# A change to a kernel

A Trainium2 kernel in Tile. Each change is traced through the code before it is run; then its result is given, and at the end why.

## The inputs

From the reference program:

~~~python
kernel_name = 'mk_adj_resnorm_d2_adj_512_c753b2'
def setup_inputs(seed: int = 0):
    np.random.seed(seed)
    _w = jnp.asarray
    def _rec_inputs():
        import jax
        import jax.numpy as jnp
        _gk = jax.random.key(seed)
        x = 7.22e-05 + 1 * jax.random.normal(jax.random.fold_in(_gk, 1), (128, 128, 512), jnp.float32)
        _w = (1.0 + jnp.arange(128, dtype=jnp.float32)) ** -0.5
        _w = _w / _w.mean()
        _pij = jnp.clip(0.03125 * _w[:, None] * _w[None, :], 0.0, 1.0)
        _a = jax.random.uniform(jax.random.fold_in(_gk, 2), (128, 128, 128)) < _pij
        adj = _a.astype(jnp.int32)
        return x, adj
    x, adj = _rec_inputs()
    def _L0_gnn_setup():
        import jax, jax.numpy as jnp
        import numpy as np
        EMBED_DIM = 512
        N_HEADS = 8
        HEAD_DIM = EMBED_DIM // N_HEADS
        NEG_INF = -1000000000.0
        key = jax.random.key(seed)
        ks = jax.random.split(key, 10)
        bs, n_agents = (64, 256)
        inputs = jax.random.normal(ks[0], (bs, n_agents, EMBED_DIM), dtype=jnp.float32)
        adj = jax.random.randint(ks[1], (bs, n_agents, n_agents), 0, 2, dtype=jnp.int32)
        s = 1.0 / np.sqrt(EMBED_DIM)
        Wq = jax.random.normal(ks[2], (EMBED_DIM, EMBED_DIM), dtype=jnp.float32) * s
        Wk = jax.random.normal(ks[3], (EMBED_DIM, EMBED_DIM), dtype=jnp.float32) * s
        Wv = jax.random.normal(ks[4], (EMBED_DIM, EMBED_DIM), dtype=jnp.float32) * s
        Wo = jax.random.normal(ks[5], (EMBED_DIM, EMBED_DIM), dtype=jnp.float32) * s
        bq = jnp.zeros((EMBED_DIM,), jnp.float32)
        bk = jnp.zeros((EMBED_DIM,), jnp.float32)
        bv = jnp.zeros((EMBED_DIM,), jnp.float32)
        bo = jnp.zeros((EMBED_DIM,), jnp.float32)
        return {'inputs': inputs, 'adj': adj, 'Wq': Wq, 'bq': bq, 'Wk': Wk, 'bk': bk, 'Wv': Wv, 'bv': bv, 'Wo': Wo, 'bo': bo}
    _L0_gnn_all = _L0_gnn_setup()
    _L0_gnn_in = {k: v for k, v in _L0_gnn_all.items() if k in ('Wq', 'bq', 'Wk', 'bk', 'Wv', 'bv', 'Wo', 'bo', )}
    del _L0_gnn_all
    def _L1_gnn_setup():
        import jax, jax.numpy as jnp
        import numpy as np
        ALPHA = 0.2
        def _leaky(x):
            return jnp.where(x >= 0, x, ALPHA * x)
        key = jax.random.key(seed)
        k1, k2, k3, k4 = jax.random.split(key, 4)
        B, N, F_in, F_out = (4, 2048, 512, 512)
        h = jax.random.normal(k1, (B, N, F_in), dtype=jnp.float32)
        W = jax.random.normal(k2, (F_in, F_out), dtype=jnp.float32) * 0.05
        a = jax.random.normal(k3, (2 * F_out, 1), dtype=jnp.float32) * 0.05
        adj = jax.random.randint(k4, (B, N, N), 0, 2, dtype=jnp.int32)
        return {'h': h, 'W': W, 'a': a, 'adj': adj}
    _L1_gnn_all = _L1_gnn_setup()
    _L1_gnn_in = {k: v for k, v in _L1_gnn_all.items() if k in ('W', 'a', )}
    del _L1_gnn_all
    return {
        "x": x,
        "adj": adj,
        "L0_gnn_Wq": _L0_gnn_in["Wq"],
        "L0_gnn_bq": _L0_gnn_in["bq"],
        "L0_gnn_Wk": _L0_gnn_in["Wk"],
        "L0_gnn_bk": _L0_gnn_in["bk"],
        "L0_gnn_Wv": _L0_gnn_in["Wv"],
        "L0_gnn_bv": _L0_gnn_in["bv"],
        "L0_gnn_Wo": _L0_gnn_in["Wo"],
        "L0_gnn_bo": _L0_gnn_in["bo"],
        "L1_gnn_W": _L1_gnn_in["W"],
        "L1_gnn_a": _L1_gnn_in["a"],
    }
~~~

## The kernel

This version passes the check below.

~~~python
from contextlib import ExitStack
import concourse.bass as bass
import concourse.tile as tile
from concourse import mybir
from concourse.masks import make_identity
from concourse._compat import with_exitstack
F32 = mybir.dt.float32
BF16 = mybir.dt.bfloat16
I32 = mybir.dt.int32
AF = mybir.ActivationFunctionType
ALU = mybir.AluOpType
AX = mybir.AxisListType
PSUM = bass.MemoryType.PSUM
H = 8
GROUP = 4
CHORES = 2
EPS = 1e-5
ALPHA = 0.2
BIG = -1e30
@with_exitstack
def kernel_body(
    ctx: ExitStack,
    tc: tile.TileContext,
    x: bass.AP,
    adj: bass.AP,
    Wq: bass.AP,
    bq: bass.AP,
    Wk: bass.AP,
    bk: bass.AP,
    Wv: bass.AP,
    bv: bass.AP,
    Wo: bass.AP,
    bo: bass.AP,
    W1: bass.AP,
    a1: bass.AP,
    out: bass.AP,
):
    nc = tc.nc
    B, P, D = x.shape
    assert P == 128 and B % GROUP == 0 and D == 4 * P
    NC = D // P
    HD = D // H
    HALF = D // 2
    QSCALE = 1.0 / float(HD) ** 0.5
    const = ctx.enter_context(tc.tile_pool(name="const", bufs=1))
    big = ctx.enter_context(tc.tile_pool(name="big", bufs=2))
    work = ctx.enter_context(tc.tile_pool(name="work", bufs=1))
    small = ctx.enter_context(tc.tile_pool(name="small", bufs=3))
    dram = ctx.enter_context(tc.tile_pool(name="dram", bufs=3, space=bass.MemoryType.DRAM))
    ps_mm = ctx.enter_context(tc.tile_pool(name="ps_mm", bufs=5, space=PSUM))
    ps_st = ctx.enter_context(tc.tile_pool(name="ps_st", bufs=1, space=PSUM))
    def psum(name):
        return ps_mm.tile([P, D], F32, name=name, tag="mm")
    ident = const.tile([P, P], F32, name="ident")
    make_identity(nc, ident)
    mhalf = const.tile([P, 1], F32, name="mhalf")
    nc.gpsimd.memset(mhalf, -0.5)
    b_rows = small.tile([2 * NC, P], F32, name="b_rows", tag="e", bufs=1)
    b_cols = const.tile([P, 2, NC], F32, name="b_cols")
    def turn_biases():
        p_b = psum("p_b")
        nc.tensor.transpose(p_b[:, : 2 * NC], b_rows, ident[: 2 * NC, : 2 * NC])
        nc.vector.tensor_scalar_mul(b_cols[:, 0, :], p_b[:, :NC], QSCALE)
        nc.vector.tensor_copy(b_cols[:, 1, :], p_b[:, NC : 2 * NC])
    def load_blocks(w, columns, queue, spread_rows=True):
        for o, t in enumerate(columns):
            if spread_rows:
                rows = w.rearrange("(q k c i) (o f) -> o q i k c f", q=4, k=2, c=2, o=2)
                for q in range(4):
                    queue.dma_start(t[32 * q : 32 * q + 32, :, :, :HALF], rows[o, q])
            else:
                rows = w.rearrange("(k c p) (o f) -> o k p c f", k=2, c=2, o=2)
                for k in range(2):
                    queue.dma_start(t[:, k, :, :HALF], rows[o, k])
    PLACE = (0, 1, 3, 6, 2, 5, 4)
    def right_blocks(t):
        return [
            lambda: nc.vector.tensor_sub(t[2], t[2], t[0]),
            lambda: nc.vector.tensor_sub(t[5], t[3], t[2]),
            lambda: nc.vector.tensor_sub(t[4], t[5], t[0]),
            lambda: nc.vector.tensor_sub(t[6], t[1], t[5]),
        ]
    def places(w):
        return [w[:, n] for n in range(7)]
    def columns(w):
        return w[:, 0:2], w[:, 2:4]
    wq = const.tile([P, 7, 2, HALF], F32, name="wq")
    wk = const.tile([P, 7, 2, HALF], F32, name="wk")
    wo = const.tile([P, 7, 2, HALF], F32, name="wo")
    w1 = const.tile([P, 7, 2, HALF + 1], F32, name="w1")
    wv = dram.tile([7, P, 2, HALF], F32, name="wv", bufs=1)
    bias_rows = const.tile([96, D], BF16, name="bias_rows")
    nc.gpsimd.memset(bias_rows, 0.0)
    ones = const.tile([96, P], BF16, name="ones")
    nc.gpsimd.memset(ones, 1.0)
    def load_wv():
        tiles = [big.tile([P, 2, 2, HALF], F32, name="wv_t", tag="v", bufs=3) for _ in range(3)]
        tiles.append(work.tile([P, 2, 2, HALF], F32, name="wv_t", tag="paT"))
        t = [tiles[n // 2][:, n % 2] for n in range(7)]
        load_blocks(Wv, tiles[:2], nc.sync)
        def write(n):
            return lambda: nc.sync.dma_start(wv[n], t[PLACE[n]])
        ops = right_blocks(t)
        return [write(0)] + ops + [write(n) for n in (4, 5, 1, 6, 3, 2)]
    def load_bias():
        bo_b = work.tile([P, D], F32, name="bo_b", tag="y")
        nc.sync.dma_start(bo_b, bo.partition_broadcast(P))
        ops = [lambda: nc.vector.tensor_sub(bo_b[:, HALF:], bo_b[:, HALF:], bo_b[:, :HALF])]
        def part(n):
            def split():
                row = slice(32 * n, 32 * n + 1)
                part = work.tile([P, D], BF16, name="b_part", tag="z")
                nc.vector.tensor_copy(part, bo_b)
                nc.vector.tensor_copy(bias_rows[row, :], part[row, :])
                nc.vector.tensor_sub(bo_b, bo_b, part)
            return split
        return ops + [part(n) for n in range(3)]
    def load_w1():
        load_blocks(W1, columns(w1), nc.sync)
        a_b = work.tile([P, 2, D], F32, name="a_b", tag="x1T")
        nc.sync.dma_start(
            a_b.rearrange("p s f -> p (s f)"),
            a1.rearrange("f o -> (f o)").partition_broadcast(P),
        )
        sums = small.tile([P, 2, 2, 2, 2], F32, name="wa", bufs=1)
        def dots(k, o, c):
            def run():
                for s in range(2):
                    scr = work.tile([P, HALF], F32, name="wa_scr", tag="y")
                    nc.vector.scalar_tensor_tensor(
                        scr,
                        w1[:, 2 * o + k, c, :HALF],
                        1.0,
                        a_b[:, s, o * HALF : (o + 1) * HALF],
                        op0=ALU.mult,
                        op1=ALU.mult,
                        accum_out=sums[:, s, k, o, c : c + 1],
                    )
            return run
        def last_column(k, o):
            def run():
                for c in range(2):
                    nc.vector.tensor_add(
                        w1[:, 2 * o + k, c, HALF:],
                        sums[:, o, k, 0, c : c + 1],
                        sums[:, o, k, 1, c : c + 1],
                    )
            return run
        every = [(k, o) for k in range(2) for o in range(2)]
        ops = [dots(k, o, c) for k, o in every for c in range(2)]
        return ops + [last_column(k, o) for k, o in every] + right_blocks(places(w1))
    X, XT, XS, Q, K, V, MF, PA, OT, X1T, X1, WH, ATT = ({} for _ in range(13))
    def spread(src):
        z = work.tile([P, 4, P], F32, name="xz", bufs=3)
        block = src.rearrange("(a i) (q e) -> q i a e", i=32, q=4)
        for q in range(4):
            nc.sync.dma_start(z[32 * q : 32 * q + 32], block[q])
        return z
    def transpose_blocks(dst, z):
        nc.vector.transpose(
            dst.rearrange("p c (a i) -> p a c i", i=32),
            z.rearrange("p a (c i) -> p a c i", i=32),
        )
    def load_x(b):
        X[b] = spread(x[b])
    def load_residual(b):
        X1[b] = work.tile([P, D], F32, name="x1", bufs=7)
        nc.sync.dma_start(X1[b], x[b])
    def transpose_x(b):
        g, j = divmod(b, GROUP)
        if j == 0:
            XT[g] = big.tile([P, NC, GROUP * P], F32, name="xT")
        transpose_blocks(XT[g][:, :, j * P : (j + 1) * P], X.pop(b))
    def sum_x(g):
        sums = big.tile([P, 3, 2, 2 * P], F32, name="xS")
        XS[g] = left_blocks(XT[g], sums)
    def load_pair(pair, tag):
        z = work.tile([P, 2, 4, P], F32, name="xz2", tag=tag)
        block = x[2 * pair : 2 * pair + 2].rearrange("b (a i) (q e) -> q i (b a) e", i=32, q=4)
        for q in range(4):
            nc.sync.dma_start(
                z[32 * q : 32 * q + 32].rearrange("p b a e -> p (b a) e"), block[q]
            )
        return z
    def left_blocks(xT, sums):
        xt = xT.rearrange("p (i c) (h t) -> p i h c t", i=2, h=2)
        a11, a12, a21, a22 = (xt[:, i, h] for h in range(2) for i in range(2))
        nc.gpsimd.tensor_add(sums[:, 0], a21, a22)
        nc.gpsimd.tensor_sub(sums[:, 1], sums[:, 0], a11)
        nc.gpsimd.tensor_sub(sums[:, 2], a11, a21)
        nc.gpsimd.tensor_sub(a21, a12, sums[:, 1])
        return (a11, a12, a21, a22, sums[:, 0], sums[:, 1], sums[:, 2])
    def strassen(bank, multiply, read, add):
        p, t = {}, {}
        def p1():
            p["y"] = bank("y")
            multiply(p["y"], 0, True)
            t[0] = read("t0", p["y"], 0)
        def p5():
            p["w"] = bank("w")
            multiply(p["w"], 4, True)
        def p6():
            multiply(p["y"], 5, False)
            t[2] = read("t2", p["y"], 1)
        def p2():
            p["x"] = bank("x")
            multiply(p["x"], 1, True)
            add(0, 0, p["x"], t[0])
        def p7():
            multiply(p["y"], 6, False)
            t[3] = read("t3", p["y"], 1)
            add(1, 1, p["w"], t[3])
        def p4():
            multiply(p["y"], 3, False)
            add(1, 0, p["y"], None)
        def p3():
            multiply(p["w"], 2, False)
            add(0, 1, p["w"], t[2])
        return [p1, p5, p6, p2, p7, p4, p3]
    def copy_out(dst, p, o, bias):
        if bias is None:
            nc.scalar.copy(dst, p)
            return
        for m in range(2):
            col = bias[:, 2 * o + m : 2 * o + m + 1]
            nc.scalar.activation(dst[:, m, :], p[:, m, :], AF.Identity, bias=col)
    def group_product(g, turn, weight, out, transposed_out, bias=None):
        def bank(role):
            tag = "abc"[("ywx".index(role) - turn) % 3]
            return ps_st.tile([P, 2, 2 * P], F32, name=f"st_{role}", tag=tag)
        def multiply(p, n, start):
            w, xs = weight(n), XS[g][n]
            for m in range(2):
                cols = slice(m * P, (m + 1) * P)
                for kc in range(2):
                    lhs, rhs = xs[:, kc, cols], w[:, kc, :]
                    if transposed_out:
                        lhs, rhs = w[:, kc, cols], xs[:, kc, :]
                    nc.tensor.matmul(
                        p[:, m, :],
                        lhs,
                        rhs,
                        start=start and m == 0 and kc == 0,
                        stop=True,
                        skip_group_check=True,
                    )
        def read(name, p, o):
            t = work.tile([P, 2, 2 * P], F32, name=f"st_{name}")
            copy_out(t, p, o, bias)
            return t
        def add(h, o, p, t):
            if t is None:
                copy_out(out(h, o), p, o, bias)
            else:
                nc.vector.tensor_add(out(h, o), p, t)
        return strassen(bank, multiply, read, add)
    def products(g):
        for h in range(2):
            Q[g, h] = big.tile([P, NC, HALF], F32, name="qT", bufs=4)
            K[g, h] = big.tile([P, NC, HALF], F32, name="kT", bufs=3)
            V[g, h] = big.tile([P, 2, D], F32, name="v", bufs=3)
        def features_first(dst):
            return lambda h, o: dst[g, h][:, 2 * o : 2 * o + 2, :]
        def tokens_first(dst):
            return lambda h, o: dst[g, h][:, :, o * HALF : (o + 1) * HALF]
        ring, todo = {}, [0, 4, 5, 1, 6, 3, 2]
        def fetch():
            if todo:
                n = todo.pop(0)
                ring[n] = work.tile([P, 2, HALF], F32, name="wv_n", bufs=3)
                nc.sync.dma_start(ring[n], wv[n])
        def fetched(n):
            fetch()
            return ring.pop(n)
        chains = [
            group_product(g, 3 * g, lambda n: wq[:, PLACE[n]], features_first(Q), True, b_cols[:, 0, :]),
            group_product(g, 3 * g + 1, lambda n: wk[:, PLACE[n]], features_first(K), True),
            group_product(g, 3 * g + 2, fetched, tokens_first(V), False),
        ]
        fetch_first = chains[1][0]
        def with_fetch():
            fetch_first()
            fetch()
            fetch()
        chains[1][0] = with_fetch
        order = [chains[0][n] for n in ((0, 3, 1, 2, 4) if g == 0 else range(5))]
        for n in range(2):
            order += [chains[n + 1][0], chains[n][6], chains[n][5]]
            order += chains[n + 1][1:5]
        return order + chains[2][5:]
    def pair_product(xs, w, add, bias=None):
        width = w.shape[-1]
        def multiply(p, n, start):
            if start and bias is not None and n in (0, 4):
                cols = slice(0, HALF) if n == 0 else slice(HALF, D)
                nc.tensor.matmul(
                    p[:, :width], ones, bias[:, cols], start=True, stop=True, skip_group_check=True
                )
                start = False
            for kc in range(2):
                nc.tensor.matmul(
                    p[:, :width],
                    xs[n][:, kc, :],
                    w[:, PLACE[n], kc, :],
                    start=start and kc == 0,
                    stop=True,
                    skip_group_check=True,
                )
        def read_out(name, p, o):
            t = work.tile([P, HALF + 1], F32, name=f"pr_{name}")
            nc.scalar.copy(t[:, :width], p[:, :width])
            return t[:, :width]
        return strassen(
            lambda role: psum(f"p_{role}"),
            multiply,
            read_out,
            lambda h, o, p, t: add(h, o, p[:, :width], t),
        )
    def load_mask(b):
        MF[b] = small.tile([P, P], I32, name="adj", bufs=2)
        nc.sync.dma_start(MF[b], adj[b])
    def mask_float(b):
        a = MF[b]
        MF[b] = small.tile([P, P], F32, name="mf", bufs=9)
        nc.scalar.copy(MF[b], a)
    def mask(b):
        nc.vector.tensor_scalar(MF[b], MF[b], 0.0, BIG, ALU.is_le, ALU.mult)
    class Softmax:
        def __init__(self, b):
            self.b = b
            q, k = (a[b // GROUP, b % GROUP // 2] for a in (Q, K))
            cols = slice(b % 2 * P, (b % 2 + 1) * P)
            self.lg = [psum(f"lg{r}").rearrange("p (c k) -> p c k", c=NC) for r in range(2)]
            for c in range(NC):
                for r in range(2):
                    rows = slice(r * HD, (r + 1) * HD)
                    nc.tensor.matmul(
                        self.lg[r][:, c, :], q[rows, c, cols], k[rows, c, cols], start=True, stop=True
                    )
        def maxima(self):
            self.pa = work.tile([P, 4, H, 32], F32, name="pa")
            by_head = self.pa.rearrange("p b h k -> p h b k")
            mf = MF[self.b].rearrange("p (b k) -> p b k", b=4)
            for r in range(2):
                nc.vector.tensor_add(
                    by_head[:, r * NC : (r + 1) * NC],
                    self.lg[r].rearrange("p c (b k) -> p c b k", b=4),
                    mf.unsqueeze(1).to_broadcast([P, NC, 4, 32]),
                )
            self.nmax = small.tile([P, H], F32, name="nmax")
            nc.vector.tensor_reduce(self.nmax, by_head, AX.XY, ALU.max, negate=True)
            self.sums = small.tile([P, H], F32, name="sums")
            self.rs = small.tile([P, H], F32, name="rs")
        def exp(self, *heads):
            for h in heads:
                nc.scalar.activation(
                    self.pa[:, :, h, :],
                    self.pa[:, :, h, :],
                    AF.Exp,
                    bias=self.nmax[:, h : h + 1],
                    accum_out=self.sums[:, h : h + 1],
                )
        def reciprocals(self, half):
            heads = slice(half * NC, (half + 1) * NC)
            nc.vector.reciprocal(self.rs[:, heads], self.sums[:, heads])
        def divide(self, *heads):
            for h in heads:
                nc.scalar.activation(
                    self.pa[:, :, h, :], self.pa[:, :, h, :], AF.Copy, scale=self.rs[:, h : h + 1]
                )
        def spread(self):
            d = dram.tile([P, 4, H * 32], F32, name="pa_dram")
            nc.sync.dma_start(d, self.pa.rearrange("p b h k -> p b (h k)"))
            self.paz = work.tile([P, 4, H * 32], F32, name="paz")
            block = d.rearrange("(a i) b e -> b i a e", i=32)
            for k in range(4):
                nc.sync.dma_start(self.paz[32 * k : 32 * k + 32], block[k])
        def transpose(self):
            self.paT = work.tile([P, H, P], F32, name="paT")
            nc.vector.transpose(
                self.paT.rearrange("p h (a i) -> p a h i", i=32),
                self.paz.rearrange("p a (h k) -> p a h k", k=32),
            )
    def attend(sm):
        b = sm.b
        v = V[b // GROUP, b % GROUP // 2][:, b % 2, :]
        p = psum("p_oT").rearrange("p (c q) -> p c q", c=NC)
        for c in range(NC):
            for r in range(2):
                h = 2 * c + r
                nc.tensor.matmul(
                    p[r * HD : (r + 1) * HD, c, :],
                    v[:, h * HD : (h + 1) * HD],
                    sm.paT[:, r * NC + c, :],
                    start=True,
                    stop=True,
                )
        pair, h = divmod(b, 2)
        def copy():
            if h == 0:
                OT[pair] = work.tile([P, NC, 2 * P], F32, name="oT")
            for c in range(NC):
                nc.scalar.activation(
                    OT[pair][:, c, h * P : (h + 1) * P],
                    p[:, c, :],
                    AF.Identity,
                    bias=b_cols[:, 1, c : c + 1],
                )
            if h == 1:
                sums = work.tile([P, 3, 2, P], F32, name="oS")
                OT[pair] = left_blocks(OT[pair], sums)
        return copy
    def norm_stats(src):
        st = small.tile([P, 6], F32, name="st")
        nc.vector.bn_stats(st, src)
        mv = small.tile([P, 2], F32, name="mv")
        nc.vector.bn_aggr(mv, st)
        with tc.high_priority(offset=400):
            ve = small.tile([P, 1], F32, name="ve")
            nc.gpsimd.tensor_scalar_add(ve, mv[:, 1:2], EPS)
            rstd = small.tile([P, 1], F32, name="rstd")
            nc.gpsimd.tensor_tensor(rstd, ve, mhalf, ALU.pow)
        return mv[:, 0:1], rstd
    def normalize(dst, stats):
        nc.vector.tensor_scalar(dst, dst, stats[0], stats[1], ALU.subtract, ALU.mult)
    def project_o(pair):
        y = {}
        def residual(b, o, src):
            dst = X1[b][:, o * HALF : (o + 1) * HALF] if o is not None else X1[b]
            nc.vector.scalar_tensor_tensor(dst, src, 0.0, dst, op0=ALU.max, op1=ALU.add)
        stats, d = {}, {}
        def store(h):
            b = 2 * pair + h
            normalize(X1[b], stats[h])
            d[h] = dram.tile([P, D], F32, name="x1_dram")
            nc.sync.dma_start(d[h], X1[b])
        def spread_both():
            store(0)
            for h in (1, 0):
                X[2 * pair + h, 1] = spread(d[h])
        def add(h, o, p, t):
            b = 2 * pair + h
            if h == 0:
                if o == 0:
                    y[0] = work.tile([P, D], F32, name="y")
                nc.vector.tensor_add(y[0][:, o * HALF : (o + 1) * HALF], p, t)
                if o == 1:
                    residual(b, None, y[0])
                    stats[0] = norm_stats(X1[b])
                    store(1)
                    later.append(spread_both)
            elif o == 1:
                nc.vector.tensor_add(t, p, t)
                residual(b, 1, t)
            else:
                residual(b, 0, p)
                stats[1] = norm_stats(X1[b])
        return pair_product(OT.pop(pair), wo, add, bias_rows)
    def transpose_x1(b):
        pair, h = divmod(b, 2)
        if h == 0:
            X1T[pair] = work.tile([P, NC, 2 * P], F32, name="x1T")
        transpose_blocks(X1T[pair][:, :, h * P : (h + 1) * P], X.pop((b, 1)))
        if h == 1:
            sums = work.tile([P, 3, 2, P], F32, name="x1S")
            X1T[pair] = left_blocks(X1T[pair], sums)
    def project_w(pair):
        for h in range(2):
            WH[2 * pair + h] = work.tile([P, 2, HALF + 1], F32, name="wh", bufs=4)
        def add(h, o, p, t):
            dst = WH[2 * pair + h][:, o, :]
            if t is None:
                nc.scalar.copy(dst, p)
            else:
                nc.vector.tensor_add(dst, p, t)
        return pair_product(X1T.pop(pair), w1, add)
    class EdgeSoftmax:
        def __init__(self, b):
            self.b = b
            s = WH[b][:, :, HALF : HALF + 1]
            self.p = psum("p_e").rearrange("p (c k) -> p c k", c=NC)
            nc.tensor.transpose(self.p[:, 0, :], s[:, 0, :].to_broadcast([P, P]), ident)
            nc.tensor.transpose(self.p[:, 1, :], MF.pop(b), ident)
            self.e = small.tile([P, P], F32, name="e", bufs=1)
            nc.scalar.activation(self.e, self.p[:, 0, :], AF.Identity, bias=s[:, 1, :])
        def maxima(self):
            e = self.e
            nc.vector.scalar_tensor_tensor(e, e, ALPHA, e, op0=ALU.mult, op1=ALU.max)
            self.att = small.tile([P, P], F32, name="att", bufs=2)
            nc.vector.tensor_add(self.att, self.p[:, 1, :], e)
            self.nmax = small.tile([P, 1], F32, name="nmax1")
            nc.vector.tensor_reduce(self.nmax, self.att, AX.X, ALU.max, negate=True)
        def exp(self):
            self.total = small.tile([P, 1], F32, name="total")
            nc.scalar.activation(self.att, self.att, AF.Exp, bias=self.nmax, accum_out=self.total)
        def divide(self):
            rt = small.tile([P, 1], F32, name="rt")
            nc.vector.reciprocal(rt, self.total)
            nc.vector.tensor_scalar(self.att, self.att, rt, None, ALU.mult)
    class Finish:
        def __init__(self, edge):
            self.b = edge.b
            p = psum("p_h")
            wh = WH.pop(self.b)[:, :, :HALF]
            nc.tensor.matmul(
                p.rearrange("p (o f) -> p o f", o=2), edge.att, wh, start=True, stop=True
            )
            self.z = work.tile([P, D], F32, name="z")
            nc.scalar.copy(self.z, p)
        def residual(self):
            z = self.z
            nc.vector.scalar_tensor_tensor(z, z, ALPHA, z, op0=ALU.mult, op1=ALU.max)
            nc.vector.tensor_add(z, z, X1.pop(self.b))
        def stats(self):
            self.st = norm_stats(self.z)
        def store(self):
            normalize(self.z, self.st)
            nc.sync.dma_start(out[self.b], self.z)
    def on(b):
        return 0 <= b < B
    engines = {
        mybir.EngineType.PE,
        mybir.EngineType.DVE,
        mybir.EngineType.Activation,
        mybir.EngineType.SP,
        mybir.EngineType.Pool,
    }
    ctx.enter_context(tc.manual_schedule(engines=engines))
    class Nothing:
        def __getattr__(self, name):
            return lambda *args: None
    none = Nothing()
    group_steps = []
    later = []
    chores = []
    sm = fin = none
    x_turns = [(), (7, 8), (8,), (8,)]
    xz = load_pair(0, "pa")
    load_blocks(Wq, columns(wq), nc.scalar)
    nc.scalar.dma_start(b_rows[:NC, :], bq.rearrange("(c p) -> c p", p=P))
    nc.scalar.dma_start(b_rows[NC:, :], bv.rearrange("(c p) -> c p", p=P))
    xz2 = load_pair(1, "paz")
    load_blocks(Wk, columns(wk), nc.sync)
    XT[0] = big.tile([P, NC, GROUP * P], F32, name="xT")
    def transpose_pair(pair, z):
        nc.vector.transpose(
            XT[0][:, :, 2 * pair * P : 2 * (pair + 1) * P].rearrange(
                "p c (b i) -> p b c i", i=32
            ),
            z.rearrange("p b a (c i) -> p (b a) c i", i=32),
        )
    def scale(n):
        nc.vector.tensor_scalar_mul(wq[:, n], wq[:, n], QSCALE)
    wq_sums = right_blocks(places(wq))
    scale(0)
    transpose_pair(0, xz)
    scale(1)
    transpose_pair(1, xz2)
    sum_x(0)
    scale(2)
    wq_sums[0]()
    scale(3)
    for op in wq_sums[1:]:
        op()
    turn_biases()
    load_x(4)
    load_x(5)
    chores += right_blocks(places(wk)) + load_wv()
    for t in range(-3, B + 9):
        pair_steps = []
        if t % GROUP == 1 and on(t + 3):
            group_steps = products((t + 3) // GROUP)
        if t % 2 == 1 and on(t - 3):
            pair_steps = project_o((t - 3) // 2)
        if t % 2 == 0 and on(t - 6):
            pair_steps = project_w((t - 6) // 2)
        def group(n=1):
            for _ in range(min(n, len(group_steps))):
                group_steps.pop(0)()
            for _ in range(min(CHORES, len(chores))):
                chores.pop(0)()
        def pair(n=1):
            for _ in range(min(n, len(pair_steps))):
                pair_steps.pop(0)()
        if on(t + 1):
            load_mask(t + 1)
        if t == -2:
            load_blocks(Wo, columns(wo), nc.sync, spread_rows=False)
            more_chores = right_blocks(places(wo)) + load_bias()
        if t == -1:
            chores += more_chores
            more_chores = load_w1()
        if t == 0:
            chores += more_chores
        last, sm = sm, Softmax(t) if on(t) else none
        while later:
            later.pop(0)()
        sm.maxima()
        group()
        edge = EdgeSoftmax(t - 7) if on(t - 7) else none
        fin.residual()
        if on(t - 2):
            load_residual(t - 2)
        edge.maxima()
        fin.stats()
        if t % GROUP == 0 and on(t + GROUP):
            sum_x(t // GROUP + 1)
        pair()
        sm.exp(0, 1, 2, 3)
        edge.exp()
        pair()
        sm.exp(4, 5)
        last.transpose()
        group()
        sm.reciprocals(0)
        sm.exp(6)
        fin.store()
        pair()
        sm.exp(7)
        edge.divide()
        pair()
        sm.reciprocals(1)
        sm.divide(0, 1, 2, 3)
        group()
        sm.divide(4, 5)
        pair()
        sm.divide(6, 7)
        if on(t + 1):
            mask_float(t + 1)
        copy_o = attend(last) if last is not none else none.copy
        if t % 2 == 0:
            copy_o()
        group()
        sm.spread()
        for b in x_turns[t % GROUP]:
            if on(t + b):
                transpose_x(t + b)
        for b in x_turns[(t + 1) % GROUP]:
            if on(t + 1 + b):
                load_x(t + 1 + b)
        if on(t + 1):
            mask(t + 1)
        pair(2)
        if t % 2 == 1:
            copy_o()
        if t % 2 == 0:
            for b in (t - 4, t - 3):
                if on(b):
                    transpose_x1(b)
        group(21 if t % GROUP == 0 else 1)
        fin = Finish(edge) if edge is not none else none
_INS = [
    "x",
    "adj",
    "L0_gnn_Wq",
    "L0_gnn_bq",
    "L0_gnn_Wk",
    "L0_gnn_bk",
    "L0_gnn_Wv",
    "L0_gnn_bv",
    "L0_gnn_Wo",
    "L0_gnn_bo",
    "L1_gnn_W",
    "L1_gnn_a",
]
def kernel(**inputs):
    import numpy as _np
    import concourse.bacc as _bacc
    from concourse.bass_utils import run_bass_kernel_spmd as _run
    nc = _bacc.Bacc("TRN2", target_bir_lowering=False, num_devices=1)
    arrays, args = {}, []
    for name in _INS:
        a = _np.ascontiguousarray(inputs[name])
        arrays[f"in_{name}_dram"] = a
        args.append(
            nc.dram_tensor(
                f"in_{name}_dram", a.shape, mybir.dt.from_np(a.dtype), kind="ExternalInput"
            ).ap()
        )
    shape = tuple(inputs["x"].shape)
    args.append(nc.dram_tensor("out_0_dram", shape, F32, kind="ExternalOutput").ap())
    with tile.TileContext(nc) as tc:
        kernel_body(tc, *args)
    r = _run(nc, [arrays], core_ids=[0])
    return r.results[0]["out_0_dram"]
~~~

## The check

Each version is built for the chip and then run in the instruction-level simulator with its race detector on. The run must end, and the outputs must be finite and agree with the reference within bounds. A version can fail by a data race, a semaphore race, a deadlock, NaN or inf, wrong values, a read of memory that it has not written, or a refusal by the build. The simulator fills memory that was never written with NaN and refuses most reads of bytes that still belong to an earlier tile. Tile gives a tile its slot at its first write; tiles of one tag take their slots in the order in which the code first writes them, while other ready work may be reordered; a deadlock over slots is found when the kernel is built.

## Change 1, to the kernel above

~~~diff
--- before.py
+++ after.py
@@ -13,7 +13,6 @@
 PSUM = bass.MemoryType.PSUM
 H = 8
 GROUP = 4
-CHORES = 2
 EPS = 1e-5
 ALPHA = 0.2
 BIG = -1e30
@@ -62,8 +61,10 @@
         nc.tensor.transpose(p_b[:, : 2 * NC], b_rows, ident[: 2 * NC, : 2 * NC])
         nc.vector.tensor_scalar_mul(b_cols[:, 0, :], p_b[:, :NC], QSCALE)
         nc.vector.tensor_copy(b_cols[:, 1, :], p_b[:, NC : 2 * NC])
-    def load_blocks(w, columns, queue, spread_rows=True):
+    def load_blocks(w, columns, queue, spread_rows=True, only=None):
         for o, t in enumerate(columns):
+            if only not in (None, o):
+                continue
             if spread_rows:
                 rows = w.rearrange("(q k c i) (o f) -> o q i k c f", q=4, k=2, c=2, o=2)
                 for q in range(4):
@@ -174,14 +175,6 @@
     def sum_x(g):
         sums = big.tile([P, 3, 2, 2 * P], F32, name="xS")
         XS[g] = left_blocks(XT[g], sums)
-    def load_pair(pair, tag):
-        z = work.tile([P, 2, 4, P], F32, name="xz2", tag=tag)
-        block = x[2 * pair : 2 * pair + 2].rearrange("b (a i) (q e) -> q i (b a) e", i=32, q=4)
-        for q in range(4):
-            nc.sync.dma_start(
-                z[32 * q : 32 * q + 32].rearrange("p b a e -> p (b a) e"), block[q]
-            )
-        return z
     def left_blocks(xT, sums):
         xt = xT.rearrange("p (i c) (h t) -> p i h c t", i=2, h=2)
         a11, a12, a21, a22 = (xt[:, i, h] for h in range(2) for i in range(2))
@@ -269,24 +262,25 @@
                 n = todo.pop(0)
                 ring[n] = work.tile([P, 2, HALF], F32, name="wv_n", bufs=3)
                 nc.sync.dma_start(ring[n], wv[n])
-        def fetched(n):
-            fetch()
-            return ring.pop(n)
         chains = [
             group_product(g, 3 * g, lambda n: wq[:, PLACE[n]], features_first(Q), True, b_cols[:, 0, :]),
             group_product(g, 3 * g + 1, lambda n: wk[:, PLACE[n]], features_first(K), True),
-            group_product(g, 3 * g + 2, fetched, tokens_first(V), False),
+            group_product(g, 3 * g + 2, ring.pop, tokens_first(V), False),
         ]
-        fetch_first = chains[1][0]
-        def with_fetch():
-            fetch_first()
-            fetch()
-            fetch()
-        chains[1][0] = with_fetch
+        def with_fetch(step, n=1):
+            def run():
+                step()
+                for _ in range(n):
+                    fetch()
+            return run
+        chains[1][0] = with_fetch(chains[1][0], 2)
+        chains[2][0] = with_fetch(chains[2][0])
+        chains[1][5] = with_fetch(chains[1][5])
+        for n in (1, 2, 3):
+            chains[2][n] = with_fetch(chains[2][n])
         order = [chains[0][n] for n in ((0, 3, 1, 2, 4) if g == 0 else range(5))]
-        for n in range(2):
-            order += [chains[n + 1][0], chains[n][6], chains[n][5]]
-            order += chains[n + 1][1:5]
+        order += [chains[1][0], *chains[0][5:], *chains[1][1:5]]
+        order += [chains[2][0], chains[1][6], chains[1][5], *chains[2][1:5]]
         return order + chains[2][5:]
     def pair_product(xs, w, add, bias=None):
         width = w.shape[-1]
@@ -533,38 +527,52 @@
     group_steps = []
     later = []
     chores = []
-    sm = fin = none
-    x_turns = [(), (7, 8), (8,), (8,)]
-    xz = load_pair(0, "pa")
-    load_blocks(Wq, columns(wq), nc.scalar)
+    sm = fin = edge = none
+    def x_turns(t):
+        if t < -1:
+            return () if t == -3 else (4, 5, 6)
+        return [b for b in [(), (t + 7, t + 8), (t + 8,), (t + 8,)][t % GROUP] if on(b)]
+    x_rows = [work.tile([P, 2, D], F32, name="x_rows", tag=tag) for tag in ("pa", "paz")]
+    for b in range(GROUP):
+        nc.sync.dma_start(x_rows[b // 2][:, b % 2, :], x[b])
+    load_blocks(Wq, columns(wq), nc.scalar, only=0)
     nc.scalar.dma_start(b_rows[:NC, :], bq.rearrange("(c p) -> c p", p=P))
     nc.scalar.dma_start(b_rows[NC:, :], bv.rearrange("(c p) -> c p", p=P))
-    xz2 = load_pair(1, "paz")
+    load_blocks(Wq, columns(wq), nc.sync, only=1)
     load_blocks(Wk, columns(wk), nc.sync)
     XT[0] = big.tile([P, NC, GROUP * P], F32, name="xT")
-    def transpose_pair(pair, z):
-        nc.vector.transpose(
-            XT[0][:, :, 2 * pair * P : 2 * (pair + 1) * P].rearrange(
-                "p c (b i) -> p b c i", i=32
-            ),
-            z.rearrange("p b a (c i) -> p (b a) c i", i=32),
+    def order_features(b):
+        rows = x_rows[b // 2][:, b % 2, :]
+        turned = work.tile([P, D], F32, name="x_turned", tag="xz", bufs=3)
+        nc.vector.tensor_copy(
+            turned.rearrange("p (c q i) -> p c q i", q=4, c=4),
+            rows.rearrange("p (q c i) -> p c q i", q=4, c=4),
         )
+        return turned
+    def transpose_rows(b, turned, copy):
+        p = psum("p_x").rearrange("p (c k) -> p c k", c=NC)
+        for c in range(NC):
+            nc.tensor.transpose(p[:, c, :], turned[:, c * P : (c + 1) * P], ident)
+        copy(XT[0][:, :, b * P : (b + 1) * P], p)
     def scale(n):
         nc.vector.tensor_scalar_mul(wq[:, n], wq[:, n], QSCALE)
     wq_sums = right_blocks(places(wq))
+    turned = [order_features(b) for b in range(2)]
+    transpose_rows(0, turned[0], nc.vector.tensor_copy)
+    transpose_rows(1, turned[1], nc.scalar.copy)
+    turned.append(order_features(2))
     scale(0)
-    transpose_pair(0, xz)
+    transpose_rows(2, turned[2], nc.scalar.copy)
+    turned.append(order_features(3))
     scale(1)
-    transpose_pair(1, xz2)
+    transpose_rows(3, turned[3], nc.vector.tensor_copy)
+    turn_biases()
     sum_x(0)
     scale(2)
     wq_sums[0]()
     scale(3)
     for op in wq_sums[1:]:
         op()
-    turn_biases()
-    load_x(4)
-    load_x(5)
     chores += right_blocks(places(wk)) + load_wv()
     for t in range(-3, B + 9):
         pair_steps = []
@@ -577,71 +585,90 @@
         def group(n=1):
             for _ in range(min(n, len(group_steps))):
                 group_steps.pop(0)()
-            for _ in range(min(CHORES, len(chores))):
+            for _ in range(min(3 * n if t == -3 else n, len(chores))):
                 chores.pop(0)()
         def pair(n=1):
             for _ in range(min(n, len(pair_steps))):
                 pair_steps.pop(0)()
         if on(t + 1):
             load_mask(t + 1)
-        if t == -2:
+        if t == -1:
             load_blocks(Wo, columns(wo), nc.sync, spread_rows=False)
-            more_chores = right_blocks(places(wo)) + load_bias()
-        if t == -1:
-            chores += more_chores
-            more_chores = load_w1()
-        if t == 0:
-            chores += more_chores
+            late_chores = right_blocks(places(wo)) + load_bias()
+        if t == 1:
+            late_chores = load_w1()
+        if t in (0, 2):
+            chores += late_chores
         last, sm = sm, Softmax(t) if on(t) else none
         while later:
             later.pop(0)()
-        sm.maxima()
-        group()
-        edge = EdgeSoftmax(t - 7) if on(t - 7) else none
-        fin.residual()
-        if on(t - 2):
-            load_residual(t - 2)
-        edge.maxima()
-        fin.stats()
-        if t % GROUP == 0 and on(t + GROUP):
-            sum_x(t // GROUP + 1)
-        pair()
-        sm.exp(0, 1, 2, 3)
-        edge.exp()
-        pair()
-        sm.exp(4, 5)
-        last.transpose()
-        group()
-        sm.reciprocals(0)
-        sm.exp(6)
-        fin.store()
-        pair()
-        sm.exp(7)
-        edge.divide()
-        pair()
-        sm.reciprocals(1)
-        sm.divide(0, 1, 2, 3)
-        group()
-        sm.divide(4, 5)
-        pair()
-        sm.divide(6, 7)
-        if on(t + 1):
-            mask_float(t + 1)
-        copy_o = attend(last) if last is not none else none.copy
-        if t % 2 == 0:
+        if t < 3:
+            sm.maxima()
+            group(2)
+            if on(t - 2):
+                load_residual(t - 2)
+            if t == 0 and on(GROUP):
+                sum_x(1)
+            sm.exp(0, 1, 2, 3)
+            last.transpose()
+            group()
+            sm.reciprocals(0)
+            sm.exp(4, 5, 6, 7)
+            sm.reciprocals(1)
+            sm.divide(0, 1, 2)
+            group()
+            copy_o = attend(last) if last is not none else none.copy
+            sm.divide(3, 4)
             copy_o()
-        group()
+            sm.divide(5, 6, 7)
+            if on(t + 1):
+                mask_float(t + 1)
+        else:
+            sm.maxima()
+            group()
+            edge = EdgeSoftmax(t - 7) if on(t - 7) else none
+            fin.residual()
+            if on(t - 2):
+                load_residual(t - 2)
+            edge.maxima()
+            fin.stats()
+            if t % GROUP == 0 and on(t + GROUP):
+                sum_x(t // GROUP + 1)
+            pair()
+            sm.exp(0, 1, 2, 3)
+            edge.exp()
+            pair()
+            sm.exp(4, 5)
+            last.transpose()
+            group()
+            sm.reciprocals(0)
+            sm.exp(6)
+            fin.store()
+            pair()
+            sm.exp(7)
+            edge.divide()
+            pair()
+            sm.reciprocals(1)
+            sm.divide(0, 1, 2, 3)
+            group()
+            sm.divide(4, 5)
+            pair()
+            sm.divide(6, 7)
+            if on(t + 1):
+                mask_float(t + 1)
+            copy_o = attend(last) if last is not none else none.copy
+            if t % 2 == 0:
+                copy_o()
+            group()
         sm.spread()
-        for b in x_turns[t % GROUP]:
-            if on(t + b):
-                transpose_x(t + b)
-        for b in x_turns[(t + 1) % GROUP]:
-            if on(t + 1 + b):
-                load_x(t + 1 + b)
+        for b in x_turns(t):
+            transpose_x(b)
+        for b in x_turns(t + 1):
+            load_x(b)
         if on(t + 1):
             mask(t + 1)
         pair(2)
-        if t % 2 == 1:
+        if t % 2 == 1 and t >= 3:
             copy_o()
         if t % 2 == 0:
             for b in (t - 4, t - 3):
~~~

### Trace

1. Hunks in order.
 - `CHORES` is removed.
 - `load_blocks` gains `only`.
 - `load_pair` is removed.
 - `fetched` becomes `ring.pop` plus `with_fetch` wrappers (tag `wv_n`, 3 slots). `order` is rewritten, so Q's last two steps run 5,6 instead of 6,5.
 - `x_turns` becomes a function.
 - The first four batches load as rows (tags `pa`, `paz`), are reordered into `x_turned` (tag `xz`, 3 slots), and are transposed on PE through `psum("p_x")` (tag `mm`).
 - `turn_biases` moves ahead of `sum_x(0)`.
 - The chore count per `group` call becomes `3 * n if t == -3 else n`.
 - Wo moves to t=-1 and W1 to t=1, with their chores added at t=0 and t=2.
 - Iterations t<3 get a short body. `copy_o` at odd t is guarded.

2. `only not in (None, o)`: with `only=None` the test is false for every o, so nothing is skipped. With 0 or 1 the other half is skipped. Wq half 0 goes on ACT and half 1 on SP, into `w[:, 0:2]` and `w[:, 2:4]`. All four loaded blocks of wq are written before `scale(0..3)`.

3. Is the new layout of XT[0] the old one? The old 32x32 transposes gave XT[32q+i, c, token] = x[token, 128q+32c+i]. The new copy puts x[token, 128q+32c+i] at column 128c+32q+i of `turned`. Transposing chunk c gives partition 32q+i, chunk c. The two are equal. `p_x` is [128,512] fp32, one bank, and its four writes go to disjoint columns. Each is a fresh transpose and nothing accumulates. The readers are DVE and ACT, both allowed on PSUM.

4. `xz` slots: `turned[3]` needs the slot of `turned[0]`, whose readers, the PE transposes of batch 0, are emitted earlier. `x_rows` is 2*512*4 = 4096 bytes per tile, the size of `pa` and `paz`. Both are released by `order_features`, long before `sm.maxima` at t=0. This closes.

5. `x_turns`: the end of t=-3 loads 4,5,6. t=-2 transposes them and loads 7. t=-1 transposes 7 and loads nothing. t=0 runs `sum_x(1)` with all four batches present, then loads 8,9 for t=1. The middle and the tail follow the old table, with the `on(b)` filter. `edge` is initialised to `none`, so `Finish(edge)` is skipped for t<3.

6. Banks and step order. Group 0: Q takes y=a, w=b, x=c; K takes y=c, w=a, x=b; V takes y=b, w=c, x=a. K's p1 needs c, freed by Q's p2. K's p5 needs a, freed by Q's p4 (`chains[0][5]`, emitted before it). K's p2 needs b, freed by Q's p3. V's p5 needs c, freed by K's p4 (`chains[1][5]`). `st_t2` is read by Q's p3 before K's p6 rewrites it. This closes.

7. Fetches: after K's p1, the ring holds 0,4. V's p1 pops 0, then 5 is fetched. K's p4 fetches 1 into the slot of 0. V's p5 pops 4 and fetches 6; p6 pops 5 and fetches 3; p2 pops 1 and fetches 2. Then p7, p4, p3 pop 6,3,2. There is no missing key and never more than three are live.

8. Are `wv` and `wk` complete before use? The initial chores number 4 + 1 + 4 + 6 = 15. At t=-3 the calls are `group(2)`, `group()`, `group()` and the tail `group(1)`: 6+3+3+3 = 15. All are emitted before the first fetch and before K's p1 at t=-2. Group 0's steps advance 5 per iteration. After t=-1, 15 of 21 are done, which is all of Q and K, as `Softmax(0)` needs.

9. Wo chores: `right_blocks` 4 plus `load_bias` 4 is 8, added at t=0. The calls take 2+1+1, and the tail `group(21)` takes the last 4. `bo_b` (tag `y`) and `b_part` (tag `z`) are finished at t=0, before `project_o` at t=3. This closes.

10. W1 chores: 8 `dots`, 4 `last_column`, 4 `right_blocks`, 16 in all, added at t=2. At t=2 (short body) the calls are `group(2)`, `group()`, `group()` and the tail `group(1)`, five chores: dots 0 to 4. Dots 5, 6, 7 are left for t=3. w1 is first needed by `project_w` at t=6; the rest are popped at t=3 and t=4, so its values are ready. `a_b` sits in tag `x1T`, next written by `transpose_x1(0)` at the end of t=4, so that tag is free in time.

11. Does the other scratch tag of `dots` collide at t=3? `scr = work.tile([P, HALF], F32, name="wa_scr", tag="y")`, in a pool with `bufs=1`. At t=3, `project_o(0)` starts, and it uses `y[0] = work.tile([P, D], F32, name="y")`: the same tag, one slot. The t=3 body on DVE, in order:
 - `group()` after `sm.maxima()`: dot 5.
 - `pair()`: p1. `pair()`: p5.
 - `group()` after `last.transpose()`: dot 6.
 - `pair()`: p6.
 - `pair()`: p2, whose `add(0, 0, p["x"], t[0])` writes `y[0][:, 0:256]`. `y[0]` now owns the slot.
 - `group()` after `sm.divide(0, 1, 2, 3)`: dot 7, which first-writes a new `wa_scr` in tag `y`.
 - Later `pair()` p7, then `pair(2)`: p4, p3. Only p3 runs `add(0, 1, ...)`, which writes the other half of `y[0]` and reads it in `residual(b, None, y[0])`.

12. Who frees the slot for dot 7? `y[0]` is released after its last accessor, the `scalar_tensor_tensor` of `residual` in p3, a DVE instruction emitted after dot 7. Dot 7 is itself a DVE instruction. `tc.manual_schedule(engines=engines)` lists DVE, so its order reads as the code's order; the Trainium skill also gives VectorE a strict FIFO queue. Dot 7 waits for `y[0]`'s release, and the release waits behind dot 7 on the same engine.

13. Could the counts be off by one? `every` has 4 pairs times 2 values of c, so 8 dots. The chore list is empty when t=2 begins (step 9). The short body has exactly three `group` calls, popping 4, and the tail pops 1. Dot 7 therefore falls on the third call of t=3, between p2 and p3. In the former code, at two chores per call, the 16 chores were added at t=0 and ended in t=1, before any `y[0]` existed. The collision is new.

14. Could reordering rescue it? p3 does not depend on dot 7, so a scheduler free to move p3's DVE work ahead of dot 7 could finish. With all five engines under manual order that freedom appears absent; the body of `manual_schedule` is not printed, so this is the remaining doubt.

15. Weighing: layout, fetch ring, banks, masks and the early loop all close. One fault stands: at t=3, `wa_scr` asks for the single `y` slot while `y[0]` is half written, and the release lies later on the same engine. The forecast is a deadlock over the slot, found when the kernel is built.

Verdict before the run: it deadlocks (chance of passing: 9 in 100).

### Result

The version deadlocked.

~~~text
DeadlockException: Deadlock detected!
Tile wa_scr_794 (needed by I-795, InstTensorScalarPtr from kernel.py::131) is waiting for a slot of tag 'y' of pool 'work' (bufs=1); all of that tag's slots are held by y_778.
Tile oT_861 (needed by I-862, InstActivation from kernel.py::397) is waiting for a slot of tag 'oT' (without tag= or offset=, a tile's tag is its name) of pool 'work' (bufs=1); all of that tag's slots are held by oT_546.
If the tiles on a line above must be live at the same time, raise bufs= for their tag or give some of them another tag.
  line 709, in kernel: with tile.TileContext(nc) as tc:
~~~

## Trying a fix

Steps 11 and 12 found it: wa_scr_794 is dot 7's scratch, y_778 is y[0], half written by p2. The oT line follows: oT_546 is read by project_o(0), which stands still. All eight dots must precede t=3; two chores per group step at t=2 supply that.

~~~diff
--- before.py
+++ after.py
@@ -586,5 +586,5 @@
             for _ in range(min(n, len(group_steps))):
                 group_steps.pop(0)()
-            for _ in range(min(3 * n if t == -3 else n, len(chores))):
+            for _ in range(min({-3: 3, 2: 2}.get(t, 1) * n, len(chores))):
                 chores.pop(0)()
         def pair(n=1):
~~~

At t=2 the calls now take 4+2+2+2 chores: all 8 dots and two last_column. Tag y is free of wa_scr before y[0] exists. Of the six left, five go at t=3 and one at t=4, none with scratch, before project_w(0) at t=6. No memory is added, and t=-3 to t=1 keep their counts. The risk is a later fault that the deadlock hid. Chance of passing: 86 in 100.

The patched version passed the check.

The run shows that the deadlock is gone and that the `oT` line needed no repair of its own; the count of ten chores at t=2 comes from the code. The patched version was not run on a chip. The patch cures the fault but gives up the one-chore pace at t=2. "All eight dots must precede t=3" is too strong: dots 5 and 6 came before p2 at t=3 without harm. The shared tag `y` still depends on these counts.

## Why change 1 failed

The deciding rule is that a one-slot tag waits for its holder's release, and that on an engine in manual order this release must not lie behind the waiting instruction. The wait is in the message; the order is in the code.

In the original kernel the count of two chores per call and the adding of W1's chores at t=0 protected these lines: the dots ended in t=0, before any `y[0]`.

On a chip. The build stops while the instructions are being ordered, so no program exists and nothing reaches a chip.

The trace in hindsight. The forecast was right, and steps 11 and 12 decided it. Step 14's doubt, whether p3's work could be moved ahead of dot 7, rested on the unprinted body of `manual_schedule`; the build's deadlock settles it. The trace did not mention the second wait, on `oT`, which was gone in the patched version.

To carry over. When chores are delayed or slowed, recount in which iteration each one is emitted, and check that its scratch tag is not by then held in a one-slot pool by a tile whose last use comes later on the same manually ordered engine.
